# A change to a kernel

A Trainium2 kernel in raw Bass. Each change is traced through the code before it is run; then its result is given, and at the end why.

## The inputs

From the reference program:

~~~python
kernel_name = 'mk_hybrid_d1_jaxref_r8_90fca9'
~~~

The reference program's inputs, by name, type and shape:

~~~text
L0_attn_a_x: float32 [4, 1024, 128]
L0_attn_a_omega_proj_w: float32 [2016, 128]
L0_attn_a_omega_proj_b: float32 [2016]
L0_attn_a_omega_out_w: float32 [128, 64]
L0_attn_a_omega_out_b: float32 [128]
L0_attn_a_vq_proj_in_w: float32 [64, 128]
L0_attn_a_vq_proj_in_b: float32 [64]
L0_attn_a_vq_proj_out_w: float32 [128, 64]
L0_attn_a_vq_proj_out_b: float32 [128]
L0_attn_a_codebook: float32 [32, 64]
L0_attn_a_omega_mix: float32 []
L0_attn_a_vq_mix: float32 []
L0_attn_a_norm_w: float32 [128]
L0_attn_b_Wq: float32 [16, 8, 128]
L0_attn_b_bq: float32 [16, 8]
L0_attn_b_Wk: float32 [16, 8, 128]
L0_attn_b_bk: float32 [16, 8]
L0_attn_b_Wv: float32 [16, 8, 128]
L0_attn_b_bv: float32 [16, 8]
L0_attn_b_Wo: float32 [128, 128]
L0_attn_b_bo: float32 [128]
L0_ffn_router_w: float32 [8, 128]
L0_ffn_w1: float32 [8, 128, 256]
L0_ffn_w2: float32 [8, 256, 128]
~~~

## The kernel

This version passes the check below. Parts that the changes do not touch are left out, as marked.

~~~python
from contextlib import ExitStack
import concourse.bass as bass
from concourse import mybir
ALU = mybir.AluOpType
ACT = mybir.ActivationFunctionType
AX = mybir.AxisListType
F32 = mybir.dt.float32
F32R = mybir.dt.float32r
I32 = mybir.dt.int32
U32 = mybir.dt.uint32
SP, PE = mybir.EngineType.SP, mybir.EngineType.PE
P = 128
B, L, D = 4, 1024, 128
TPB = L // P
BLK = 512
NBLK = B * L // BLK
TPK = BLK // P
LNA = 4
# ... lines 19 to 21 left out
E, HID = 8, 256
CH = HID // P
H, DH = 16, 8
HG = 4
NG = H // HG
RB = 32
STEPS = 2 * TPB
BSTEPS = NG * STEPS
LN_EPS, RMS_EPS, NORM_EPS = 1e-5, 1e-6, 1e-12
# ... lines 31 to 33 left out
def ds(start, n):
    return bass.ds(start, n)
# ... lines 36 to 44 left out
RT = (2 * L + E * (P - 1)) // P
TG = 4
RGROUPS = -(-RT // TG)
PAIRS = -(-RT // 2)
GROUPS = B * NG
STEP0, STEP1 = -STEPS, GROUPS * STEPS
ACT_BANKS = 3
def act_task(s):
    G, kk = divmod(s, STEPS)
# ... lines 54 to 70 left out
    G, kk = divmod(s, STEPS)
# ... lines 72 to 81 left out
def bank_order():
    AR, DR = {}, {}
# ... lines 84 to 95 left out
def hybrid_layer(nc, a, out):
    AR, DR = bank_order()
    ctx = ExitStack()
    with ctx:
        def sb(name, shape, dt=F32):
            return ctx.enter_context(nc.sbuf_tensor(name, shape, dt))
# ... lines 102 to 113 left out
        SC = sb("SC", [P, 4096])
# ... lines 115 to 126 left out
        bqk = sb("bqk", [P, 2 * NG])
        nwb = sb("nwb", [P, D])
        cbb = sb("cbb", [P, D])
        small = sb("small", [P, 64])
        ones = sb("ones", [P, P])
# ... lines 132 to 144 left out
        qf = SC[:, 3072:4096].rearrange("p (u n) -> p u n", u=2)
# ... lines 146 to 168 left out
        st = sb("st", [P, LNA * TPK, 6])
        mv = sb("mv", [P, LNA * TPK, 2])
        ve = sb("ve", [P, LNA * TPK])
        rs = sb("rs", [P, LNA * TPK])
        mv2 = sb("mv2", [P, NBLK * TPK, 2])
        rs2 = sb("rs2", [P, NBLK * TPK])
        nt = sb("nt", [P, LNA * TPK])
# ... lines 176 to 182 left out
        ixfb = sb("ixfb", [P, TPB, 2])
        d2 = sb("d2", [P, TPB])
        ed2 = sb("ed2", [P, TPB])
# ... lines 186 to 192 stand in the diff
        upsum = sb("upsum", [P, E, E])
        ends = sb("ends", [P, E])
        firstr = sb("firstr", [P, E])
        place = sb("place", [P, TPB, E])
# ... lines 197 to 235 left out
        pad = sb("pad", [1, 1])
# ... lines 237 to 239 left out
        six = ps("six", [P, 6, BLK])
        big, s1 = six[:, 0:4], six[:, 4:6]
        sm = six[:, 2:6].rearrange("p (r a) n -> p r (a n)", a=2)
        acc = ps("acc", [P, BLK])
        misc = ps("misc", [P, BLK])
        act_banks = (six[:, 0, :], six[:, 1, :], misc[:])
        S = {n: sem(n) for n in (
            "x0_loaded", "x1_loaded", "x2_loaded", "x3_loaded", "cst_loaded", "w1_loaded", "w2_loaded",
            "wom_loaded", "vq_loaded", "attw_loaded", "wqk_loaded", "ub_loaded", "bu0_loaded", "bu1_loaded",
            "dve_step", "h_ready", "lnt_done", "ht_ready", "hlo_ready",
            "wqk_split", "pool_zeroed", "fills_done",
            "hm_ready", "vqp_done", "par_done", "par_taken", "ubt_done", "nn_ready", "om_done", "om_taken",
# ... lines 252 to 263 left out
        G_ = S.__getitem__
# ... lines 265 to 268 left out
        def low_count(kind, n):
            return sum(LN_BLOCKS[1:kind]) + n + 1
        def sparse_index(f, b):
            return B * f + b
# ... lines 273 to 279 left out
        def h_copied(kind, n):
            if ("ln", kind, n) in AR:
                return G_("act_taken"), AR["ln", kind, n] + 1
            return G_("ht_ready"), ln_beside(kind, n)
        def mx_taken(G, half):
            return G_("mx_ready"), 2 * G + half + 1
        def act_taken(*key):
# ... lines 287 to 291 left out
        def bank_a2(n):
            return six[:, n, :] if n < 6 else acc[:] if n == 6 else six[:, 3, :]
        line_bank, unit_bank = s1[:, 0, :], big[:, 2, :]
        def result_bank(n):
            return big[:, 3, :] if n % 2 else acc[:]
# ... lines 297 to 312 stand in the diff
            for b in range(B):
                sp.dma_start(x[:, b * L:(b + 1) * L], xv[:, b, :]).then_inc(x_loaded[b], 16)
# ... lines 315 to 329 left out
            for hv in range(2):
                if hv:
                    sp.wait_ge(G_("lnt_done"), NBLK)
# ... lines 333 to 340 left out
            for hv in range(2):
                sp.wait_ge(G_("par_taken"), 4 * (hv + 1))
                for b in range(B):
                    sp.dma_start(Ub[hv * 32:(hv + 1) * 32, b, :],
                                 par_buf[hv][b:b + 1, :].rearrange("o (i j) -> o i j", j=OD)
                                 ).then_inc(G_("ub_loaded"), 16)
            sp.wait_ge(G_("ub_loaded"), 32 * B)
# ... lines 348 to 352 left out
            def load_lines(f, b):
                n = sparse_index(f, b)
                sp.wait_ge(G_(f"sent{b}"), 16 * SEND * (f + 1))
                if n >= 2:
                    sp.wait_ge(G_("lines_turned"), RGROUPS * (n - 1))
# ... lines 358 to 390 left out
        def _(pl):
# ... lines 392 to 405 left out
            def send(f, b):
                n = sparse_index(f, b)
                pl.wait_ge(G_("dest_ready"), n + 1)
                if f == 0:
                    pl.wait_ge(G_(f"emptied{b}"), 16)
                for i in range(TPB):
                    for k in range(2):
                        pl.indirect_dma_start(xs[b], bass.IndirectOffsetOnAxis(ap=dest[:, b, k, i:i + 1], axis=0),
                                              hbs[:, b, i, :], None).then_inc(G_(f"sent{b}"), 16)
            def fetch(f, b, i):
                for k in range(2):
                    pl.indirect_dma_start(lines_back[b][:, k, i, :], None, yd[b],
                                          bass.IndirectOffsetOnAxis(ap=dest[:, b, k, i:i + 1], axis=0)
                                          ).then_inc(G_(f"back{b}{i // TPK}"), 16)
            def fetch_start(f, b):
                wait_kept(pl, f, b)
                for sent in ((0, 1), (), (2, 3), ())[b]:
                    pl.wait_ge(G_(f"sent{sent}"), 16 * SEND * (f + 1))
                if b == 3:
                    pl.wait_ge(G_("mixed"), 2 * sparse_index(f, 0) + 2)
            def fetch_batch(f, b):
                fetch_start(f, b)
                for i in range(TPB):
                    fetch(f, b, i)
            def residual_add(n):
                pl.wait_ge(G_("t_ready"), n + 1)
                pl.tensor_tensor(x[:, n * BLK:(n + 1) * BLK], x[:, n * BLK:(n + 1) * BLK], tA[:, n % 2, :],
                                 ALU.add).then_inc(G_("x1_ready"), 1)
            def low_part(kind, n):
                pl.wait_ge(*h_copied(kind, n))
                pl.tensor_tensor(hTl[:, ds((n % 4) * BLK, BLK)], hf_block(n), hTh[:, ds((n % 4) * BLK, BLK)]
                                 .bitcast(F32), ALU.subtract).then_inc(G_("hlo_ready"), 1)
# ... lines 438 to 440 left out
            for s, (hi, lo) in enumerate(((wqh, wql), (wkh, wkl))):
                pl.tensor_copy(hi[:], wq4[:, s]).then_inc(G_("wqk_split"), 1)
                pl.wait_ge(G_("wqk_split"), 2 * s + 1)
                pl.tensor_tensor(lo[:], wq4[:, s], hi[:].bitcast(F32), ALU.subtract).then_inc(G_("wqk_split"), 1)
            for n in range(6):
                residual_add(n)
            send(0, 0)
            for n in range(6, NBLK):
                residual_add(n)
            send(0, 1)
            pl.wait_ge(G_("wqk_split"), 4)
# ... lines 452 to 460 stand in the diff
                pl.tensor_tensor(xb, xb, cbb[:].rearrange("p (o c) -> p o c", o=1).broadcast_to([P, TPK, D]),
                                 ALU.add).then_inc(G_("x_biased"), 1)
            def group_values(g):
                v = Vst.rearrange("p (t h d) -> p t h d", t=TPB, d=DH)[:, :, HG * g:HG * (g + 1), :]
                pl.tensor_tensor(Vg[:, g % 2, :, :, 0:DH], v, one.broadcast_to([P, TPB, HG, DH]), ALU.mult).then_inc(G_("vg_ready"), 1)
            def split_out(G, task):
                if G == 0:
                    pl.wait_ge(G_("qkp_taken"), task + 1)
                else:
                    pl.wait_ge(*act_taken("proj", G, task))
# ... lines 471 to 475 left out
                pl.tensor_tensor(dst, qf[:, task % 2, :], tr[:, task % 2, :].bitcast(F32), ALU.add
                                 ).then_inc(G_("qk_split"), 1)
            link = Chain(pl, G_("pool_step"))
            def minus_max(G, half):
# ... lines 480 to 484 left out
                link(pl.tensor_tensor(mxr[:], mxc[:], mh[:, :, :, 24], ALU.add))
                pl.tensor_scalar(mh[:, :, :, 25], mxr[:], -1.0, None, ALU.mult).then_inc(G_("mx_ready"), 1)
            def shift_queries(G, half):
                pl.wait_ge(*act_taken("turn", G, half))
                qh = Q[:, G % NG, half * BLK:(half + 1) * BLK]
# ... lines 490 to 524 stand in the diff
                    group_values(g + 1)
                shift_queries(G, 1)
                if G + 2 < GROUPS:
                    split_out(G + 2, 1)
                if G + 1 < GROUPS:
# ... lines 530 to 538 stand in the diff
                if G + 1 < GROUPS:
                    shift_queries(G + 1, 0)
                if G + 2 < GROUPS:
                    split_out(G + 2, 3)
                if g == NG - 1 and b < B - 1:
                    pl.wait_ge(*act_taken("v", 2 * b + 3))
                    pl.wait_ge(G_("pv_done"), STEPS * G)
# ... lines 546 to 556 stand in the diff
            def ht_out(kind, n, guard=None):
                act.wait_ge(*h_turned(kind, n))
                if guard is not None:
                    act.wait_ge(*guard)
                ring = ("ln", kind, n) in AR
                bank = act_banks[AR["ln", kind, n] % ACT_BANKS] if ring else misc[:]
                act.activation(VH[:, ds(1024 + (n % 2) * BLK, BLK)], bank, ACT.Copy)
                act.activation(hTh[:, ds((n % 4) * BLK, BLK)], bank, ACT.Copy
                               ).then_inc(G_("act_taken" if ring else "ht_ready"), 1)
            for n in range(NBLK):
                act.wait_ge(G_("lnt_done"), ln_count(0, n))
                act.activation(hTa[:, n * BLK:(n + 1) * BLK], bank_a1(n), ACT.Copy,
                               accum_out=hsum[:, n:n + 1]).then_inc(G_("ht_ready"), 1)
            def square_sums(n):
                act.wait_ge(G_("a2_done"), n + 1)
                if n:
                    act.wait_ge(G_("a2_sq"), n)
                for i in range(TPK):
# ... lines 575 to 580 stand in the diff
                act.wait_ge(G_("rows_turned"), 2 * sparse_index(f, b) + u + 1)
                if f or b:
                    act.wait_ge(G_("lgs_done"), sparse_index(f, b))
                act.activation(hfs[:, u * BLK:(u + 1) * BLK], rows_bank(f, b), ACT.Copy).then_inc(G_("rows_stored"), 1)
            def second_weight(f, b):
                act.wait_ge(G_("d2_ready"), sparse_index(f, b) + 1)
                act.activation(ed2[:], d2[:], ACT.Exp).then_inc(G_("ed2_ready"), 1)
            def lines_out(f, b, g):
# ... lines 589 to 593 left out
                act.activation(hTs[:, n % 2, 0:w], line_bank[:, 0:w], ACT.Copy).then_inc(G_("lines_stored"), 1)
            def result_out(f, b, g):
# ... lines 596 to 600 left out
                act.activation(ys[:, n % 3, 0:w], result_bank(n)[:, 0:w], ACT.Copy).then_inc(G_("yg_stored"), 1)
# ... lines 602 to 608 left out
            def experts(f):
                lines_out(f, 0, 0)
                for s in range(PAIRS * B):
                    b, q = divmod(s, PAIRS)
                    if q % 2 == 0 and s + 2 < PAIRS * B:
                        lines_out(f, *divmod(s // 2 + 1, RGROUPS))
# ... lines 615 to 627 stand in the diff
                    square_sums(n)
                for u in range(2):
# ... lines 630 to 676 stand in the diff
                    return
                if task[0] == "v":
                    if task[1] >= 2 and task[1] % 2 == 0:
                        act.wait_ge(G_("vg_ready"), 2 * task[1])
                    act.activation(Vst[:, (task[1] % 2) * BLK:(task[1] % 2 + 1) * BLK], taken_bank(*task), ACT.Copy
                                   ).then_inc(G_("act_taken"), 1)
                elif task[0] == "proj":
                    proj_out(*task[1:])
                elif task[0] == "turn":
                    if 2 * task[1] + task[2]:
                        act.wait_ge(G_("q_shifted"), 2 * task[1] + task[2])
                    act.activation(turned[:], taken_bank(*task), ACT.Copy).then_inc(G_("act_taken"), 1)
                elif task[0] == "rows":
                    act.activation(oT2[:, task[2] * BLK:(task[2] + 1) * BLK], taken_bank(*task), ACT.Copy
                                   ).then_inc(G_("act_taken"), 1)
                else:
                    ht_out(2, task[2], lo_free(2, task[2]))
            def acc_out(i):
# ... lines 695 to 697 left out
                act.activation(accS, acc[:], ACT.Copy).then_inc(G_("acc_stored"), 1)
            for s in range(STEP0, STEP1):
# ... lines 700 to 703 left out
                for j in range(HG if s >= 0 else 0):
# ... lines 705 to 709 left out
                    act.activation(PB[:, s % 3, j, :], scores, ACT.Exp).then_inc(G_("act_taken"), 1)
                    if j == 2 and s % 8 == 1 and s > 1:
                        acc_out(s // 8 - 1)
                if s // STEPS == GROUPS - 1:
                    routed_late(s % STEPS)
# ... lines 715 to 721 stand in the diff
            link = Chain(dve, G_("dve_step"))
            def rsqrt(v, y, t):
                yi = y.bitcast(I32)
                link(dve.tensor_scalar(yi, v.bitcast(I32), 1, None, ALU.arith_shift_right))
                link(dve.tensor_scalar(yi, yi, -1.0, RSQRT_MAGIC, ALU.mult, ALU.add))
                for _ in range(3):
                    link(dve.tensor_tensor(t, y, y, ALU.mult))
                    link(dve.scalar_tensor_tensor(out=t, in0=t, scalar=-0.5, in1=v, op0=ALU.mult, op1=ALU.mult))
                    link(dve.scalar_tensor_tensor(out=y, in0=t, scalar=1.5, in1=y, op0=ALU.add, op1=ALU.mult))
            def ln_stats(n, tiles=TPK):
# ... lines 732 to 734 left out
                dve.memset(pad[:], 0.0)
                for i in range(tiles):
                    ins = dve.bn_aggr(mv[:, i, :], st[:, i, :])
                link(ins)
# ... lines 739 to 756 stand in the diff
                    ins = dve.tensor_scalar(dst[:, i, :], x[:, ds(n * BLK + i * D, D)], mean[:, c, 0:1],
                                            scale[:, c:c + 1], ALU.subtract, ALU.mult)
                ins.then_inc(G_("h_ready"), 1)
            def ln_norm(kind, n):
                if n:
                    dve.wait_ge(*h_turned(kind, n - 1))
                if kind == 2:
                    ln_apply(n, hb, n, mv2, rs2)
                else:
                    ln_apply(n, hb, 0)
# ... lines 767 to 774 left out
            for n in range(0, NBLK, LNA):
# ... lines 776 to 779 left out
                if n == LNA:
# ... lines 781 to 787 left out
                    dve.tensor_tensor(cbrow, s1[0:1, 1, 256:256 + D], row[0:1, 2, :], ALU.add
                                      ).then_inc(G_("cbr_taken"), 1)
                for k in range(LNA):
# ... lines 791 to 796 stand in the diff
            dve.tensor_copy(cbb[:], s1[:, 0, 0:D]).then_inc(G_("cbb_ready"), 1)
            dve.wait_ge(G_("ht_ready"), NBLK)
            dve.wait_ge(G_("cst_loaded"), 16)
            hs2 = hsum[:].rearrange("p (b u) -> p b u", u=2)
            link(dve.tensor_tensor(hm[:], hs2[:, :, 0], hs2[:, :, 1], ALU.add))
# ... lines 802 to 836 left out
            dve.tensor_tensor(vqT[:], vqT[:], vT[:], ALU.add).then_inc(G_("vq_ready"), 1)
# ... lines 838 to 862 left out
            def rms_norm(n, blocks):
                tiles = blocks * TPK
# ... lines 865 to 868 left out
                for k in range(blocks):
                    if n + k >= 2:
                        dve.wait_ge(G_("x1_ready"), n + k - 1)
# ... lines 872 to 877 left out
            def rows_stats(b, u):
                for i in range(TPK):
                    c = TPK * u + i
                    ins = dve.bn_stats(st[:, c, :], x[:, b * L + c * D:b * L + (c + 1) * D])
                return ins
            def rows_scale():
                link(dve.memset(pad[:], 0.0))
                for c in range(TPB):
                    ins = dve.bn_aggr(mv[:, c, :], st[:, c, :])
                link(ins)
                link(dve.tensor_scalar(ve[:, 0:TPB], mv[:, 0:TPB, 1], LN_EPS, None, ALU.add))
                ln_rsqrt(TPB)
            def rows_apply(f, b, u):
                for i in range(TPK):
                    c = TPK * u + i
                    ins = dve.tensor_scalar(hbs[:, b, c, :], x[:, b * L + c * D:b * L + (c + 1) * D],
                                            mv[:, c, 0:1], rs[:, c:c + 1], ALU.subtract, ALU.mult)
                ins.then_inc(G_("rows_ready"), 1)
            def batch_top_two(f, b):
                n = sparse_index(f, b)
                dve.wait_ge(G_("lgs_done"), n + 1)
                link(dve.tensor_copy(lgb[:], route_bank(f, b)[:, 64:64 + TPB * E].rearrange("p (t e) -> p t e", e=E)))
                for i in range(TPB):
                    ins = dve.max(m8b[:, i, :], lgb[:, i, :])
                link(ins)
                dve.tensor_tensor(d2[:], m8b[:, :, 1], m8b[:, :, 0], ALU.subtract).then_inc(G_("d2_ready"), 1)
                for i in range(TPB):
                    ins = dve.max_index(ixb[:, i, :], m8b[:, i, :], lgb[:, i, :])
                link(ins)
                link(dve.tensor_copy(ixfb[:], ixb[:, :, 0:2]))
                io = iota[:, 0:E].rearrange("p (o e) -> p o e", o=1).broadcast_to([P, TPB, E])
# ... lines 909 to 915 stand in the diff
                link(dve.tensor_scalar(eds2[:], ed2[:], 1.0, None, ALU.add))
                link(dve.reciprocal(pw[:, b, 0, :], eds2[:]))
                link(dve.tensor_tensor(pw[:, b, 1, :], ed2[:], pw[:, b, 0, :], ALU.mult))
            def batch_places(f, b):
                dve.wait_ge(G_("rank_done"), sparse_index(f, b) + 1)
                rank = route_bank(f, b)[:, 128:128 + TPB * E].rearrange("p (t e) -> p t e", e=E)
# ... lines 922 to 942 left out
            def add_results(f, b, u):
                dve.wait_ge(G_(f"back{b}{u}"), 16 * TPB * (f + 1))
                for k in range(2):
                    for i in range(TPK * u, TPK * (u + 1)):
                        xt = x[:, b * L + i * D:b * L + (i + 1) * D]
                        ins = dve.scalar_tensor_tensor(out=xt, in0=lines_back[b][:, k, i, :],
                                                       scalar=pw[:, b, k, i:i + 1], in1=xt, op0=ALU.mult, op1=ALU.add)
                    if k == 0:
                        link(ins)
                ins.then_inc(G_("mixed"), 1)
# ... lines 953 to 960 left out
            def rows(f, b):
                if f == 0:
                    dve.wait_ge(G_("x1_ready"), 2 * b + 2)
                rows_stats(b, 0)
                link(rows_stats(b, 1))
                rows_scale()
                for u in range(2):
                    rows_apply(f, b, u)
            def experts_begin():
                rms_norm(*RMS_GROUPS[0])
                rms_norm(*RMS_GROUPS[1])
                rows(0, 0)
                rms_norm(*RMS_GROUPS[2])
# ... lines 974 to 1019 stand in the diff
                    normalise(8 * B - 1, misc[:]).then_inc(G_("o_normed"), 1)
                elif e in (3, 4):
                    dve.wait_ge(G_("wo_done"), e - 2)
                    add_output(B - 1, e - 3, misc[:]).then_inc(G_("x_added"), 1)
# ... lines 1024 to 1050 left out
            def side_task(s):
# ... lines 1052 to 1054 left out
                slot = taken_slot(*task)[:, 0:BLK]
                if task[0] == "out":
                    normalise(task[1], slot).then_inc(G_("max_taken"), 1)
                else:
# ... lines 1059 to 1068 stand in the diff
                if s < STEP1 - STEPS:
                    maxima(s, 0)
                side_task(s)
# ... lines 1072 to 1077 left out
                if (G, kk) in late_results:
                    add_results(0, *late_results[G, kk])
                if (G, kk) in late_stats:
                    attention_stats(late_stats[G, kk])
                if (G, kk - 2) in late_stats:
# ... lines 1083 to 1091 stand in the diff
                    add_results(1, b, u)
        @block.tensor
        def _(pe):
            def ln_transpose(kind, n, bank):
                pe.wait_ge(G_("h_ready"), ln_count(kind, n))
                for i in range(TPK):
                    ins = pe.transpose(bank[:, i * P:(i + 1) * P], hb[:, i, :], ident)
                return ins
            pe.wait_ge(G_("cst_loaded"), 16)
            for n in range(NBLK):
# ... lines 1102 to 1106 left out
                ins.then_inc(G_("lnt_done"), 1)
                if n == LNA - 1:
# ... lines 1109 to 1114 left out
                    pe.matmul(s1[:, 0, 0:D], ones[0:1, :], cbrow, start=True, stop=True).then_inc(G_("cbb_done"), 1)
# ... lines 1116 to 1173 left out
            def turn_rows(f, b, u):
                n = 2 * sparse_index(f, b) + u
                pe.wait_ge(G_("rows_ready"), n + 1)
                if u or b:
                    pe.wait_ge(G_("rows_stored"), n)
                for i in range(TPK):
                    ins = pe.transpose(rows_bank(f, b)[:, i * P:(i + 1) * P], hbs[:, b, TPK * u + i, :], ident)
                ins.then_inc(G_("rows_turned"), 1)
            def batch_router(f, b):
                pe.wait_ge(G_("rows_stored"), 2 * sparse_index(f, b) + 2)
                if f or b:
                    pe.wait_ge(G_("dest_ready"), sparse_index(f, b))
                else:
                    pe.wait_ge(G_("t_ready"), 1)
                for i in range(TPB):
                    ins = pe.matmul(route_bank(f, b)[:, 64 + i * E:64 + (i + 1) * E], hfs[:, i * P:(i + 1) * P], rwf[:],
                                    start=True, stop=True)
                ins.then_inc(G_("lgs_done"), 1)
            def batch_rank(f, b):
# ... lines 1193 to 1219 stand in the diff
                n = PAIRS * sparse_index(f, b) + q
                group = RGROUPS * sparse_index(f, b) + q // 2
                pe.wait_ge(G_("lines_stored"), group + 1)
# ... lines 1223 to 1237 left out
            def lines_result(f, b, q):
# ... lines 1239 to 1241 left out
                if q % 2 == 0 and group >= 2:
                    pe.wait_ge(G_("yg_stored"), group - 1)
                if f and group == RGROUPS * B:
                    pe.wait_ge(G_("acc_stored"), 8 * B)
                for r in range(2 * q, min(RT, 2 * q + 2)):
                    for c in range(CH):
                        at = (r % 2 * CH + c) * P
                        ins = pe.matmul(result_bank(group)[:, r % TG * D:(r % TG + 1) * D], sqs[:, n % 3, at:at + P],
                                        w2f[:, ds(expert_at[b, r] + c * D, D)],
# ... lines 1251 to 1275 stand in the diff
            def experts_begin():
                for n in range(NBLK - 1):
                    second_rows(n)
                for u in range(2):
                    turn_rows(0, 0, u)
                pe.wait_ge(G_("wqk_loaded"), 48)
# ... lines 1282 to 1317 stand in the diff
                    turn_output(misc[:]).then_inc(G_("ot_done"), 1)
                elif e == 1:
                    pe.wait_ge(G_("o_normed"), 1)
                    output_transpose(0, misc[:]).then_inc(G_("obt_done"), 1)
                elif e == 2:
                    pe.wait_ge(G_("obt_stored"), 1)
                    output_transpose(1, misc[:]).then_inc(G_("obt_done"), 1)
                elif e == 3:
                    pe.wait_ge(G_("obt_stored"), 2)
                    output_times_wo(0, misc[:]).then_inc(G_("wo_done"), 1)
                elif e == 4:
                    pe.wait_ge(G_("x_added"), 1)
                    output_times_wo(1, misc[:]).then_inc(G_("wo_done"), 1)
                elif e == 5:
                    pe.wait_ge(G_("x_added"), 2)
            def project(G, task, bank):
                wh, wl = ((wkh, wkl), (wqh, wql))[task % 2]
                g, block = G % NG, 2 * (G // NG) + task // 2
                return three(bank, wh[:, g, :], wl[:, g, :], (block % 4) * BLK)
# ... lines 1337 to 1358 left out
            def free_bank(*key):
                n = AR[key]
                if n >= ACT_BANKS:
                    pe.wait_ge(G_("act_taken"), n - ACT_BANKS + 1)
# ... lines 1363 to 1368 left out
            def scores(s, j):
                G, kk = divmod(s, STEPS)
                u, t = divmod(kk, TPB)
                bank = free_bank("exp", s, j)
                if j == 0 and t == 0:
                    pe.wait_ge(G_("q_shifted"), 2 * G + u + 1)
                rows = slice(RB * j, RB * (j + 1))
                pe.matmul(bank, K[rows, G % NG, t * P:(t + 1) * P], Q[rows, G % NG, u * BLK:(u + 1) * BLK],
                          start=True, stop=True).then_inc(G_("act_filled"), 1)
            def first_pass(s, i):
# ... lines 1379 to 1383 left out
                for c in range(2):
                    j = (HG - 1) * c if i else 1 + c
                    rows = slice(RB * j, RB * (j + 1))
# ... lines 1387 to 1389 left out
            def times_values(s, half):
                G, kk = divmod(s, STEPS)
                t = kk % TPB
                if half == 0:
                    pe.wait_ge(*act_taken("exp", s, HG - 1))
# ... lines 1395 to 1404 left out
            def fill_for_act(s):
# ... lines 1406 to 1413 left out
                elif task[0] == "proj":
                    if task[2] in (0, 2) and task[1] % NG == 0:
                        pe.wait_ge(G_("hlo_ready"), low_count(2, 2 * (task[1] // NG) + task[2] // 2))
                    project(*task[1:], free_bank(*task)).then_inc(G_("act_filled"), 1)
# ... lines 1418 to 1420 left out
                else:
                    ln_transpose(task[1], task[2], free_bank(*task)).then_inc(G_("act_filled"), 1)
            def fill_for_max(s):
# ... lines 1424 to 1429 left out
                else:
                    pe.wait_ge(*act_taken("rows", task[1], 1))
# ... lines 1432 to 1438 stand in the diff
            first_pass(STEP0, 0)
            fill_for_max(STEP0)
# ... lines 1441 to 1469 left out
def kernel(**inputs):
# ... lines 1471 to 1494 left out
    rows = np.arange(P) % RB
# ... lines 1496 to 1522 left out
~~~

## The check

Each version is built for the chip and then run in the instruction-level simulator with its race detector on. The run must end, and the outputs must be finite and agree with the reference within bounds. A version can fail by a data race, a semaphore race, a deadlock, NaN or inf, wrong values, a read of memory that it has not written, or a refusal by the build. The simulator fills memory that was never written with NaN and refuses most reads of bytes that still belong to an earlier tile.

## Change 1, to the kernel above

~~~diff
--- before.py
+++ after.py
@@ -186,7 +186,7 @@
         eds2 = sb("eds2", [P, TPB])
         pw = sb("pw", [P, B, 2, TPB])
         hot = sb("hot", [P, 2, TPB, E])
-        both = sb("both", [P, TPB * E])
+        both = sb("both", [P, (TPB + 1) * E])
         upto = sb("upto", [P, E, E])
         tilesi = sb("tilesi", [P, E], I32)
         tilesf = sb("tilesf", [P, E])
@@ -297,16 +297,16 @@
         def route_bank(f, b):
             return six[:, 0, :] if f == 0 and b == 0 else s1[:, 1, :]
         def rows_bank(f, b):
-            return six[:, 3, :] if f and b < 3 else misc[:]
+            return six[:, 3, :] if f and b < 2 else misc[:]
         def pair_count(n):
             return PAIRS * (n // RGROUPS) + min(PAIRS, 2 * (n % RGROUPS) + 2)
         def wait_kept(engine, f, b):
             for k in range(3):
                 engine.wait_ge(G_(f"kept{k}"), 16 * RGROUPS // 3 * (sparse_index(f, b) + 1))
-        def first_bank(task):
-            return misc[:] if task % 2 else acc[:]
-        def routed_beside(f, b):
-            return (b + 2 if b < 2 else None) if f == 0 else 3 if b == 0 else None
+        def routed_beside(f, s):
+            for b, first in ((3, 0),) if f == 0 else ((2, 0), (3, 5)):
+                if 0 <= s - first <= 11:
+                    yield b, s - first
         @block.sync
         def _(sp):
             xv = a["x"].rearrange("b (p i) d -> p b (i d)", p=P)
@@ -452,9 +452,10 @@
             pl.memset(Vg[:], 0.0).then_inc(G_("pool_zeroed"), 1)
             pl.wait_ge(G_("pool_zeroed"), 1)
             pl.memset(Vg[:, :, :, :, DH:DH + 1], 1.0).then_inc(G_("pool_zeroed"), 1)
-            send(0, 2)
-            send(0, 3)
-            fetch_batch(0, 0)
+            for b in range(2, B):
+                send(0, b)
+            for b in range(2):
+                fetch_batch(0, b)
             def bias_block(n):
                 pl.wait_ge(G_("h_ready"), ln_count(2, n))
                 xb = x[:, ds(n * BLK, BLK)].rearrange("p (t c) -> p t c", c=D)
@@ -490,35 +491,30 @@
                 pl.tensor_tensor(qh, turned[:], qh.bitcast(F32), ALU.add).then_inc(G_("q_shifted"), 1)
             low_part(2, 0)
             low_part(2, 1)
+            fetch_start(0, 2)
+            for i in range(4):
+                fetch(0, 2, i)
             for t in range(4):
                 split_out(0, t)
+            for i in range(4, TPB):
+                fetch(0, 2, i)
+            fetch_batch(0, 3)
             pl.wait_ge(*act_taken("v", 1))
             pl.wait_ge(G_("pool_zeroed"), 2)
             group_values(0)
             for t in range(4):
                 split_out(1, t)
             pl.memset(MX, 0.0).then_inc(G_("mx_zeroed"), 1)
-            fetch_start(0, 1)
-            for i in range(4):
-                fetch(0, 1, i)
             minus_max(0, 0)
             pl.wait_ge(G_("cbb_ready"), 1)
             bias_block(0)
             bias_block(1)
-            for i in range(4, 7):
-                fetch(0, 1, i)
             shift_queries(0, 0)
-            fetch(0, 1, 7)
             minus_max(0, 1)
             for G in range(GROUPS):
                 b, g = divmod(G, NG)
                 if G + 2 < GROUPS:
                     split_out(G + 2, 0)
-                if b == 0:
-                    if g % 2 == 0:
-                        fetch_start(0, 2 + g // 2)
-                    for i in range(2):
-                        fetch(0, 2 + g // 2, 4 * (g % 2) + i)
                 if g < NG - 1:
                     if G:
                         pl.wait_ge(G_("pv_done"), STEPS * G)
@@ -530,9 +526,6 @@
                     minus_max(G + 1, 0)
                 if G + 2 < GROUPS:
                     split_out(G + 2, 2)
-                if b == 0:
-                    for i in range(2, 4):
-                        fetch(0, 2 + g // 2, 4 * (g % 2) + i)
                 if g < 2 and b < B - 1:
                     low_part(2, 2 * b + 2 + g)
                     bias_block(2 * b + 2 + g)
@@ -546,11 +539,9 @@
                     group_values(0)
                 if G + 1 < GROUPS:
                     minus_max(G + 1, 1)
-            for b in range(3):
+            for b in range(B):
                 send(1, b)
-            fetch_batch(1, 0)
-            send(1, 3)
-            for b in range(1, B):
+            for b in range(B):
                 fetch_batch(1, b)
         @block.scalar
         def _(act):
@@ -575,6 +566,20 @@
                     ins = act.activation(sqA[:, i * D:(i + 1) * D], bank_a2(n)[:, i * P:(i + 1) * P], ACT.Square,
                                          accum_out=ssq[:, n * TPK + i:n * TPK + i + 1])
                 ins.then_inc(G_("a2_sq"), 1)
+            bqs = small[:, 8:8 + NG]
+            def proj_out(G, task):
+                n = 4 * G + task
+                if n >= 2:
+                    act.wait_ge(G_("qk_split"), n - 1)
+                g, q = G % NG, task % 2
+                bias = bqs[:, g:g + 1] if q else bqk[:, NG + g:NG + g + 1]
+                if G == 0:
+                    act.wait_ge(G_("qkp_done"), task + 1)
+                    bank = misc[:]
+                else:
+                    bank = taken_bank("proj", G, task)
+                act.activation(qf[:, q, :], bank, ACT.Identity, bias=bias, scale=DH ** -0.5 if q else 1.0
+                               ).then_inc(G_("act_taken" if G else "qkp_taken"), 1)
             def lo_free(kind, n):
                 return G_("hlo_ready"), low_count(kind, n) - 2
             def rows_out(f, b, u):
@@ -615,13 +620,15 @@
                     square_pair(f, b, q)
                     if s % 2 and s >= 3:
                         result_out(f, *divmod((s - 3) // 2, RGROUPS))
-                    route = routed_beside(f, b)
-                    if route and q in (5, 6):
-                        rows_out(f, route, q - 5)
-                    elif route and q == 9:
-                        second_weight(f, route)
-                    elif not f and b == 3 and q == 11:
-                        ht_out(2, 0)
+                    for route, k in routed_beside(f, s):
+                        if k in (4, 5):
+                            rows_out(f, route, k - 4)
+                        elif k == 9:
+                            second_weight(f, route)
+                    if not f and (b, q) in ((2, 11), (3, 2)):
+                        ht_out(2, b - 2)
+                    elif not f and b == 3 and q in (3, 4, 5, 6):
+                        proj_out(0, q - 3)
                 result_out(f, B - 1, RGROUPS - 1)
             def experts_begin():
                 for n in range(NBLK - 1):
@@ -630,47 +637,28 @@
                     rows_out(0, 0, u)
                 square_sums(NBLK - 1)
                 second_weight(0, 0)
-                for u in range(2):
-                    rows_out(0, 1, u)
-                second_weight(0, 1)
-                act.wait_ge(G_("ub_loaded"), 32 * B)
-            def attention_begin():
+                for b in range(1, 3):
+                    for u in range(2):
+                        rows_out(0, b, u)
+                    second_weight(0, b)
                 act.wait_ge(G_("attw_loaded"), 64)
                 act.activation(bqs, bqk[:, 0:NG], ACT.Copy, scale=DH ** -0.5).then_inc(G_("qs_ready"), 1)
-                ht_out(2, 1)
                 act.wait_ge(G_("qs_ready"), 1)
-                for t in range(4):
-                    proj_out(0, t)
+                act.wait_ge(G_("ub_loaded"), 32 * B)
             def routed_late(kk):
-                if kk in (4, 5, 7, 8, 11, 12):
-                    i = (4, 5, 7, 8, 11, 12).index(kk)
-                    rows_out(1, i // 2, i % 2)
-                elif kk in (9, 13):
-                    second_weight(1, (kk - 9) // 4)
+                if kk in (5, 6, 9, 10):
+                    rows_out(1, kk // 9, (kk + 1) % 2)
+                elif kk in (11, 14):
+                    second_weight(1, kk // 14)
             def attention_end(e):
                 if e in (2, 3):
                     act.wait_ge(G_("obt_done"), e - 1)
                     act.activation(oT2[:, (e - 2) * BLK:(e - 1) * BLK], misc[:], ACT.Copy).then_inc(G_("obt_stored"), 1)
-            def proj_out(G, task):
-                n = 4 * G + task
-                if n >= 2:
-                    act.wait_ge(G_("qk_split"), n - 1)
-                g, q = G % NG, task % 2
-                bias = bqs[:, g:g + 1] if q else bqk[:, NG + g:NG + g + 1]
-                if G == 0:
-                    act.wait_ge(G_("qkp_done"), task + 1)
-                    bank = first_bank(task)
-                else:
-                    bank = taken_bank("proj", G, task)
-                act.activation(qf[:, q, :], bank, ACT.Identity, bias=bias, scale=DH ** -0.5 if q else 1.0
-                               ).then_inc(G_("act_taken" if G else "qkp_taken"), 1)
             def taken_bank(*key):
                 act.wait_ge(G_("act_filled"), AR[key] + 1)
                 return act_banks[AR[key] % ACT_BANKS]
-            bqs = small[:, 8:8 + NG]
             experts_begin()
             experts(0)
-            attention_begin()
             def side_task(s):
                 task = act_task(s)
                 if task is None:
@@ -715,7 +703,6 @@
             acc_out(8 * B - 1)
             for e in range(6):
                 attention_end(e)
-            second_weight(1, 2)
             experts(1)
         @block.vector
         def _(dve):
@@ -739,18 +726,16 @@
                 link(dve.tensor_scalar(ve[:, 0:tiles], mv[:, 0:tiles, 1], LN_EPS, None, ALU.add))
             def ln_rsqrt(tiles=TPK):
                 rsqrt(ve[:, 0:tiles], rs[:, 0:tiles], nt[:, 0:tiles])
-            def attention_stats(n):
-                tiles = slice(TPK * n, TPK * (n + 1))
-                for i in range(TPK):
-                    ins = dve.bn_stats(st[:, i, :], x[:, ds(n * BLK + i * D, D)])
+            def attention_stats(b):
+                rows_stats(b, 0)
+                link(rows_stats(b, 1))
+                link(dve.memset(pad[:], 0.0))
+                for c in range(TPB):
+                    ins = dve.bn_aggr(mv2[:, TPB * b + c, :], st[:, c, :])
                 link(ins)
-                dve.memset(pad[:], 0.0)
-                for i in range(TPK):
-                    ins = dve.bn_aggr(mv2[:, TPK * n + i, :], st[:, i, :])
-                link(ins)
-                link(dve.tensor_scalar(ve[:, 0:TPK], mv2[:, tiles, 1], LN_EPS, None, ALU.add))
-            def attention_rsqrt(n):
-                rsqrt(ve[:, 0:TPK], rs2[:, TPK * n:TPK * (n + 1)], nt[:, 0:TPK])
+                link(dve.tensor_scalar(ve[:, 0:TPB], mv2[:, TPB * b:TPB * (b + 1), 1], LN_EPS, None, ALU.add))
+            def attention_rsqrt(b):
+                rsqrt(ve[:, 0:TPB], rs2[:, TPB * b:TPB * (b + 1)], nt[:, 0:TPB])
             def ln_apply(n, dst, k, mean=mv, scale=rs):
                 for i in range(TPK):
                     c = k * TPK + i
@@ -791,6 +776,7 @@
                     if n:
                         dve.wait_ge(G_("lnt_done"), n + k - LNA + 1)
                     ln_apply(n + k, hbA[:, k], k)
+            dve.memset(both[:, TPB * E:(TPB + 1) * E], 0.0)
             dve.tensor_tensor(upto[:], iota[:, 0:E].rearrange("p (e o) -> p e o", o=1).broadcast_to([P, E, E]),
                               iota[:, 0:E].rearrange("p (o e) -> p o e", o=1).broadcast_to([P, E, E]), ALU.is_ge)
             dve.wait_ge(G_("cbb_done"), 1)
@@ -909,7 +895,7 @@
                 for k in range(2):
                     ins = dve.tensor_tensor(hot[:, k], io, ixfb[:, :, k:k + 1].broadcast_to([P, TPB, E]), ALU.is_equal)
                 link(ins)
-                dve.tensor_tensor(both[:].rearrange("p (t e) -> p t e", e=E), hot[:, 0], hot[:, 1], ALU.add
+                dve.tensor_tensor(both[:, 0:TPB * E].rearrange("p (t e) -> p t e", e=E), hot[:, 0], hot[:, 1], ALU.add
                                   ).then_inc(G_("both_ready"), 1)
             def batch_weights(f, b):
                 dve.wait_ge(G_("ed2_ready"), sparse_index(f, b) + 1)
@@ -974,46 +960,63 @@
                 batch_top_two(0, 0)
                 batch_weights(0, 0)
                 batch_places(0, 0)
+                rows(0, 1)
                 rms_norm(*RMS_GROUPS[3])
-                rows(0, 1)
                 batch_top_two(0, 1)
+                rows(0, 2)
                 batch_places(0, 1)
                 batch_weights(0, 1)
+                batch_top_two(0, 2)
+                batch_places(0, 2)
+                batch_weights(0, 2)
             def experts(f):
                 for s in range(PAIRS * B):
                     b, q = divmod(s, PAIRS)
                     relu_pair(f, b, q)
-                    route = routed_beside(f, b)
-                    if route and q in (0, 1):
-                        if q == 0 and f == 0:
-                            dve.wait_ge(G_("x1_ready"), 2 * route + 2)
-                        link(rows_stats(route, q))
-                    elif route and q == 2:
-                        rows_scale()
-                    elif route and q in (3, 4):
-                        rows_apply(f, route, q - 3)
-                    elif route and q == 8:
-                        batch_top_two(f, route)
-                    elif route and q == 10:
-                        batch_places(f, route)
-                    elif route and q == 11:
-                        batch_weights(f, route)
-                    elif b == 3 and q in (6, 7):
-                        add_results(f, 0, q - 6)
-                    elif not f and b == 3 and q in (8, 10):
-                        attention_stats((q - 8) // 2)
-                    elif not f and b == 3 and q in (9, 11):
-                        attention_rsqrt((q - 9) // 2)
-                        if q == 9:
-                            ln_norm(2, 0)
+                    for route, k in routed_beside(f, s):
+                        if k == 0:
+                            if f == 0:
+                                dve.wait_ge(G_("x1_ready"), 2 * route + 2)
+                            rows_stats(route, 0)
+                            link(rows_stats(route, 1))
+                        elif k == 1:
+                            rows_scale()
+                        elif k == 2:
+                            for u in range(2):
+                                rows_apply(f, route, u)
+                        elif k == 7:
+                            batch_top_two(f, route)
+                        elif k == 10:
+                            batch_places(f, route)
+                        elif k == 11:
+                            batch_weights(f, route)
+                    if f:
+                        if b == 3 and q in (3, 4):
+                            add_results(1, 0, q - 3)
+                    elif b == 2 and q in (7, 8):
+                        add_results(0, 0, q - 7)
+                    elif b == 2 and q == 9:
+                        attention_stats(0)
+                    elif b == 2 and q == 10:
+                        attention_rsqrt(0)
+                        ln_norm(2, 0)
+                    elif b == 3 and q == 1:
+                        ln_norm(2, 1)
+                    elif b == 3 and q in (4, 5):
+                        add_results(0, 1, q - 4)
+                    elif b == 3 and q == 7:
+                        attention_stats(1)
+                    elif b == 3 and q == 8:
+                        attention_rsqrt(1)
             def routed_late(kk):
-                if kk in (0, 2, 6):
-                    rows(1, (0, 2, 6).index(kk))
-                elif kk in (4, 8, 12):
-                    batch_top_two(1, kk // 4 - 1)
-                    batch_places(1, kk // 4 - 1)
-                    if kk < 12:
-                        batch_weights(1, kk // 4 - 1)
+                if kk in (0, 2):
+                    rows(1, kk // 2)
+                elif kk in (7, 12):
+                    batch_top_two(1, kk // 12)
+                elif kk == 10:
+                    batch_places(1, 0)
+                elif kk == 13:
+                    batch_weights(1, 0)
             def attention_end(e):
                 if e == 0:
                     dve.wait_ge(G_("ot_done"), 1)
@@ -1059,10 +1062,8 @@
                     add_output(task[1], task[2], slot).then_inc(G_("max_taken"), 1)
             experts_begin()
             experts(0)
-            ln_norm(2, 1)
-            late_stats = {(0, 1): 2, (0, 9): 3, (2, 9): 4, (3, 9): 5, (4, 9): 6, (5, 9): 7}
-            late_results = {(-1, 14): (1, 0), (-1, 15): (1, 1), (1, 4): (2, 0), (2, 4): (2, 1), (3, 4): (3, 0),
-                            (4, 4): (3, 1)}
+            late_stats = {(2, 4): 2, (4, 9): 3}
+            late_results = {(-1, 13): (2, 0), (0, 4): (2, 1), (2, 9): (3, 0), (3, 4): (3, 1)}
             for s in range(STEP0, STEP1):
                 G, kk = divmod(s, STEPS)
                 b, g = divmod(G, NG)
@@ -1083,9 +1084,10 @@
                     attention_rsqrt(late_stats[G, kk - 2])
                 if G == GROUPS - 1:
                     routed_late(kk)
+            batch_places(1, 1)
+            batch_weights(1, 1)
             for e in range(6):
                 attention_end(e)
-            batch_weights(1, 2)
             experts(1)
             for b in range(1, B):
                 for u in range(2):
@@ -1193,27 +1195,27 @@
                 pe.wait_ge(G_("both_ready"), sparse_index(f, b) + 1)
                 if f == 0 and b == 0:
                     pe.wait_ge(G_("tri_ready"), 1)
-                rank, all_lines = route_bank(f, b)[:, 128:128 + TPB * E], route_bank(f, b)[:, 192:192 + E]
+                rank = route_bank(f, b)[:, 128:128 + (TPB + 1) * E]
                 pe.matmul(rank, tri[:], both[:], start=True, stop=False, skip_group_check=True)
-                for d in range(1, TPB):
-                    pe.matmul(rank[:, d * E:], ones[:], both[:, 0:(TPB - d) * E], start=False, stop=(d == TPB - 1),
-                              skip_group_check=True)
-                for i in range(TPB):
-                    ins = pe.matmul(all_lines, ones[:], both[:, i * E:(i + 1) * E], start=(i == 0), stop=(i == TPB - 1))
+                for d in range(1, TPB + 1):
+                    ins = pe.matmul(rank[:, d * E:], ones[:], both[:, 0:(TPB + 1 - d) * E], start=False, stop=(d == TPB),
+                                    skip_group_check=True)
                 ins.then_inc(G_("rank_done"), 1)
             expert_at = {}
-            def turn_lines(f, b, g):
-                n = RGROUPS * sparse_index(f, b) + g
+            def find_experts(f, b, g):
                 pe.wait_ge(G_("tw_ready"), sparse_index(f, b) + 1)
-                pe.wait_ge(G_(f"line{g}"), 16 * (sparse_index(f, b) + 1))
-                if n:
-                    pe.wait_ge(G_("lines_stored"), n)
                 _, experts = nc.values_load_multi_w_load_instructions(
                     tw[0:1, b, TG * g:min(RT, TG * (g + 1))], engines=[PE], min_val=0, max_val=HID * (E - 1),
                     skip_runtime_bounds_check_because="VectorE bounds each of them when it writes them")
                 for i, at in enumerate(experts):
+                    expert_at[b, TG * g + i] = at
+            def turn_lines(f, b, g):
+                n = RGROUPS * sparse_index(f, b) + g
+                pe.wait_ge(G_(f"line{g}"), 16 * (sparse_index(f, b) + 1))
+                if n:
+                    pe.wait_ge(G_("lines_stored"), n)
+                for i in range(min(TG, RT - TG * g)):
                     r = TG * g + i
-                    expert_at[b, r] = at
                     ins = pe.transpose(line_bank[:, i * P:(i + 1) * P], lines_in[b][:, r, :], ident)
                 ins.then_inc(G_("lines_turned"), 1)
             def lines_hidden(f, b, q):
@@ -1251,25 +1253,37 @@
                                         start=(c == 0), stop=(c == CH - 1))
                 ins.then_inc(G_("yp_done"), 1)
             def experts(f):
+                find_experts(f, 0, 0)
                 turn_lines(f, 0, 0)
+                find_experts(f, 0, 1)
                 for s in range(PAIRS * B):
                     b, q = divmod(s, PAIRS)
                     if q % 2 == 0 and s + 2 < PAIRS * B:
                         turn_lines(f, *divmod(s // 2 + 1, RGROUPS))
+                    elif q % 2 and s + 3 < PAIRS * B:
+                        find_experts(f, *divmod((s + 3) // 2, RGROUPS))
                     lines_hidden(f, b, q)
                     if s:
                         units_turned(f, *divmod(s - 1, PAIRS))
                     if s >= 2:
                         lines_result(f, *divmod(s - 2, PAIRS))
-                    route = routed_beside(f, b)
-                    if route and q in (5, 6):
-                        turn_rows(f, route, q - 5)
-                    elif route and q == 7:
-                        batch_router(f, route)
-                    elif route and q == 9:
-                        batch_rank(f, route)
-                    elif not f and b == 3 and q == 11:
-                        ln_transpose(2, 0, misc[:]).then_inc(G_("lnt_done"), 1)
+                    for route, k in routed_beside(f, s):
+                        if k in (4, 5):
+                            turn_rows(f, route, k - 4)
+                        elif k == 7:
+                            batch_router(f, route)
+                        elif k == 10:
+                            batch_rank(f, route)
+                    if not f and (b, q) in ((2, 11), (3, 2)):
+                        ln_transpose(2, b - 2, misc[:]).then_inc(G_("lnt_done"), 1)
+                    elif not f and b == 3 and q in (3, 4, 5, 6):
+                        if q == 3:
+                            pe.wait_ge(G_("wqk_split"), 4)
+                        if q in (3, 5):
+                            pe.wait_ge(G_("hlo_ready"), low_count(2, q // 4))
+                        if q > 3:
+                            pe.wait_ge(G_("qkp_taken"), q - 3)
+                        project(0, q - 3, misc[:]).then_inc(G_("qkp_done"), 1)
                 units_turned(f, B - 1, PAIRS - 1)
                 for q in (PAIRS - 2, PAIRS - 1):
                     lines_result(f, B - 1, q)
@@ -1282,36 +1296,22 @@
                 batch_router(0, 0)
                 second_rows(NBLK - 1)
                 batch_rank(0, 0)
-                for u in range(2):
-                    turn_rows(0, 1, u)
-                batch_router(0, 1)
-                batch_rank(0, 1)
+                for b in range(1, 3):
+                    for u in range(2):
+                        turn_rows(0, b, u)
+                    batch_router(0, b)
+                    batch_rank(0, b)
                 pe.wait_ge(G_("w1_loaded"), 16)
                 pe.wait_ge(G_("w2_loaded"), 16)
-            def attention_begin():
-                pe.wait_ge(*h_copied(2, 0))
-                ln_transpose(2, 1, misc[:]).then_inc(G_("lnt_done"), 1)
-                pe.wait_ge(G_("wqk_split"), 4)
-                for t in range(4):
-                    if t % 2 == 0:
-                        pe.wait_ge(G_("hlo_ready"), low_count(2, t // 2))
-                    if t == 0:
-                        pe.wait_ge(G_("yg_stored"), RGROUPS * B - 1)
-                    elif t == 1:
-                        pe.wait_ge(*h_copied(2, 1))
-                    else:
-                        pe.wait_ge(G_("qkp_taken"), t - 1)
-                    project(0, t, first_bank(t)).then_inc(G_("qkp_done"), 1)
             def routed_late(kk):
-                if kk in (3, 4, 6, 7, 10, 11):
-                    i = (3, 4, 6, 7, 10, 11).index(kk)
-                    if i == 0:
+                if kk in (4, 5, 8, 9):
+                    if kk == 4:
                         pe.wait_ge(*max_taken("max", STEP1 - STEPS - 1, 1))
-                    turn_rows(1, i // 2, i % 2)
-                elif kk in (5, 9, 13):
-                    batch_router(1, (kk - 5) // 4)
-                elif kk in (8, 12, 15):
-                    batch_rank(1, kk // 4 - 2 if kk < 15 else 2)
+                    turn_rows(1, kk // 8, kk % 2)
+                elif kk in (7, 12):
+                    batch_router(1, kk // 12)
+                elif kk in (10, 15):
+                    batch_rank(1, kk // 15)
             def attention_end(e):
                 if e == 0:
                     pe.wait_ge(G_("acc_stored"), 8 * B)
@@ -1432,7 +1432,6 @@
                     output_times_wo(task[2], free_slot(*task)).then_inc(G_("max_filled"), 1)
             experts_begin()
             experts(0)
-            attention_begin()
             pe.wait_ge(G_("rlp_done"), PAIRS * B)
             pe.wait_ge(G_("yg_stored"), RGROUPS * B)
             pe.wait_ge(G_("qkp_taken"), 4)
~~~

### Trace

1. Hunks in order.
- `both` grows to 72 columns (+32 bytes).
- `rows_bank` sends (1,2) to `misc`. `first_bank` goes. `routed_beside` becomes a generator over `s`.
- Pool: sends, fetches, `low_part` and `split_out` are reordered.
- ACT: `proj_out` moves up and reads `misc` for G=0. `ht_out(2,0)` and `ht_out(2,1)` move to (2,11) and (3,2), and the projections to (3,3..6). `routed_late` handles batches 0 and 1.
- DVE: `attention_stats` works per batch over `mv2`/`rs2`. A memset fills the tail of `both`. The routing, norm and result slots move.
- PE: `batch_rank` folds the totals into `rank`. `find_experts` is split off. Transposes and projections move into `experts`. `attention_begin` goes with its waits: `h_copied(2,0)`, `yg_stored`, `h_copied(2,1)`, `hlo_ready`, `qkp_taken`, `wqk_split`.

2. Constants: RT = (2048 + 8·127)//128 = 3064//128 = 23. So RGROUPS = 6, PAIRS = 12, and `experts` runs s = 0..47. (2,11) is s=35, (3,2) is s=38 and (3,3) is s=39.

3. `batch_rank`: `rank` is columns 128..199, 72 wide. The first matmul writes all 72 with start=True, and its last 8 come from the zeroed tail of `both`. Step d adds `both[:, 0:(9-d)*8]` at column 8d. At d=1 that is 64 columns at 8, at d=4 it is 40 at 32, and at d=8 it is 8 at 64. Columns 192..199 receive tiles 7, 6, ..., 0 once each, which is the total that `all_lines` held. Is the tail written first? DVE's `both[:, TPB * E:...]` memset precedes every `both_ready` increment on that engine, with many chained operations between. The values agree.

4. Routing beside experts(0): batch 3 has k = s. DVE does stats at 0, scale at 1, apply at 2, top two at 7, places at 10 and weights at 11. PE turns rows at 4 and 5, runs the router at 7 and the rank at 10. `turn_rows` waits `rows_stored` ≥ n, so the second half does not overwrite `misc` before ACT copies it.

5. Beside experts(1): batch 2 starts at s=0 and batch 3 at s=5. Does batch 3 clobber `mv`/`rs`? Batch 2 applies at s=2, and batch 3 takes stats into `st` at 5 and scales at 6. `d2`/`ed2`: batch 2 weights come at s=11 and batch 3 top two at s=12. `hfs`: ACT's batch 3 copy at s=9 waits `lgs_done` ≥ 6+1 = 7, supplied by the batch 2 router at s=7. `route_bank`: the batch 3 router at s=12 waits `dest_ready` ≥ 7, from batch 2 places at s=10. These hold.

6. Pool in phase 0: `fetch_batch(0, 1)` waits for batch 1's kept results, which are produced around s=25. `low_part(2, 0)` then waits for ACT's copy at s=35. PE's project at s=39 needs that low part, and Pool needs nothing later than s=35 to give it. `fetch_start(0, 2)` comes after both low parts, so PE's s=41 wait for `low_count(2, 1)` forms no cycle. `split_out(0,0)` follows the first half of batch 2's fetches. ACT's `proj_out(0,2)` at s=41 waits `qk_split` ≥ 1, and batch 2's results finish before that. No deadlock is visible here.

7. DVE stats: batch 0 results are added at (2,7..8), stats at (2,9), rsqrt at (2,10), then `ln_norm(2, 0)`. Batch 2 results are at (-1,13) and (0,4), stats at (2,4). Batch 3 results are at (2,9) and (3,4), stats at (4,9). All are in order.

8. `misc` at s=35: PE's `ln_transpose(2, 0, misc[:])`. Its previous reader was `rows_out(0,3,1)` at ACT s=5, copied long before. DVE's `h_ready` and the `lines_stored` waits carry the order.

9. `misc` at s=38: PE writes `ln_transpose(2, 1, misc[:])`. Can ACT still be reading block 0? `lines_hidden(3,2)` waits `lines_stored` ≥ 18+1+1 = 20. Group 19 is stored by ACT's `lines_out` at s=36, after `ht_out(2,0)` at s=35. ScalarE is strict FIFO, so this closes even without `h_copied(2,0)`.

10. `misc` at s=39: PE issues `project(0, 0, misc[:])`. ACT's `ht_out(2, 1)` at s=38 reads `misc` twice, into `VH` and into `hTh`. Which PE wait covers those reads?
- `wqk_split` ≥ 4 is Pool's weight split, unrelated.
- `hlo_ready` ≥ `low_count(2, 3//4)` = `low_count(2, 0)` is met by `low_part(2,0)`, which waits only for block 0's copy.
- `if q > 3` skips the `qkp_taken` wait at q=3.
- `lines_hidden(3,3)` prints `lines_stored` ≥ 20, a store from ACT s=36.
- No `turn_lines` runs at odd s.
- `lines_result(3,1)` has q odd, so its `yg_stored` wait is skipped.

11. Could the left-out waits in `lines_hidden`, `units_turned` or `lines_result` close it? They would have to rest on the increment of `ht_out(2,1)` itself or on an ACT increment issued after it, meaning s=39 or later. The first there is `square_pair(3,3)`, which consumes pair 39, begun by this very `lines_hidden`. The calls that follow handle pairs 38 and 37, whose squares ACT makes before `ht_out(2,1)`. Those lines are not printed, but the pipeline leaves nothing fitting.

12. The removed code held exactly this edge. Task 0 used `acc`, and task 1, the first into `misc`, ran `pe.wait_ge(*h_copied(2, 1))`. In the new code block 1's copy is awaited only through `low_count(2, 1)` at q=5, two projections too late. At s=39 PE goes from the transpose through the calls for pairs 39, 38 and 37 to a write of `misc`, while ACT may still be at `square_pair(3,2)` or inside its two 512-column copies. Both use the same bank and all quadrants. The Trainium skill's PSUM page says a TensorE write and a ScalarE read on one bank and quadrant must be semaphore-guarded.

13. Later projections: at q=4, 5 and 6 PE waits `qkp_taken` ≥ 1, 2 and 3, each from ACT's read of the previous task, so `misc` is safe there. `proj_out` uses `bqs` after `qs_ready`. Its closure over the later `taken_bank` is not reached for G=0.

14. `find_experts` loads four PE registers one group earlier. Register pressure rises a little; nothing printed shows a refusal.

15. Weighing: the rank fold, the routing slots and the fetch order hold. The unordered pair is ACT's read of `misc` in `ht_out(2, 1)` against PE's `project(0, 0, misc[:])`. A race detector should report this pair whatever the timing. If the copy actually loses, block 1 would also be wrong, but the race would be met first. The forecast is a data race on the `misc` bank.

Verdict before the run: it fails with a data race (chance of passing: 14 in 100).

### Result

The version failed with a data race.

~~~text
RaceCondition: Single-core race (core 0)
READ(x) without proper synchronization with prior op WRITE(x) which is DVE instruction #612, but this READ is only synchronized with DVE instructions through #611.
Prior Instruction I-6207 : DVE TensorScalarPtr wait:S[dve_step]>=248 out=[dt.float32@x_set+512:[[4096, 128], [1, 128]]] in=[dt.float32@hbs_set+1536:[[4096, 128], [1, 128]], dt.float32@pw_set+12:[[64, 128], [1, 1]], dt.float32@x_set+512:[[4096, 128], [1, 128]]] op0=AluOpType.mult reverse0=False op1=AluOpType.add reverse1=False apply_transpose=False is_tensor_scalar_addr=False is_scalar_tensor_tensor=True is_tensor_tensor_scan=False negate_second_output=False 
Current Instruction I-6218 : DVE BNStats out=[dt.float32@st_set+24:[[96, 128], [1, 6]]] in=[dt.float32@x_set+512:[[4096, 128], [1, 128]]] 
Prior Instruction Traceback:
  File
~~~

## Trying a fix

The message names another pair than the trace. Its prior write, DVE #612, is `x` from element 512 with `pw` at 12: `add_results(0, 0, 1)`, k = 1, i = 4. The read is `BNStats` into `st` at 24, c = 4, in `rows_stats(0, 1)`. The last `link` before it follows k = 0, hence coverage only through #611. The change set this off by making `attention_stats(0)` read both halves at (2,9), right after the second half's results at (2,8); formerly links lay between. Batch 1 has the same shape at (3,5) and (3,7). Waiting on `mixed`, raised once per half in batch order, for 2b + 2 serves every call, the late ones too. The message is cut at its traceback. Steps 10 and 12 name a second slip: `project(0, 0, misc[:])` lacks the removed `h_copied(2, 1)` wait, restored here.

~~~diff
--- before.py
+++ after.py
@@ -728,4 +728,5 @@
                 rsqrt(ve[:, 0:tiles], rs[:, 0:tiles], nt[:, 0:tiles])
             def attention_stats(b):
+                dve.wait_ge(G_("mixed"), 2 * b + 2)
                 rows_stats(b, 0)
                 link(rows_stats(b, 1))
@@ -1279,4 +1280,5 @@
                     elif not f and b == 3 and q in (3, 4, 5, 6):
                         if q == 3:
+                            pe.wait_ge(*h_copied(2, 1))
                             pe.wait_ge(G_("wqk_split"), 4)
                         if q in (3, 5):
~~~

`mixed` reaches 2b + 2 only with the last result of batch b, issued earlier on the same queue, so the reads become ordered without a deadlock. At s=39 PE waits for ACT's copy at s=38 after issuing `units_turned` for pair 38 and `lines_result` for pair 37, so that copy can be reached. The main risk is a further fault hidden by the first, likely in buffers or banks whose definitions are left out, since `proj_out` now runs inside `experts`. Chance of passing: 68 in 100.

The patched version failed with a data race.

~~~text
RaceCondition: Single-core race (core 0)
WRITE(ed2) without proper synchronization with prior op READ(ed2) which is DVE instruction #1572, but this WRITE is only synchronized with DVE instructions through #1559.
Prior Instruction I-7985 : DVE TensorScalarPtr wait:S[ed2_ready]>=5 out=[dt.float32@eds2_set:[[8, 128], [1, 8]]] in=[dt.float32@ed2_set:[[8, 128], [1, 8]], 1] op0=AluOpType.add reverse0=False op1=AluOpType.bypass reverse1=False apply_transpose=False is_tensor_scalar_addr=False is_scalar_tensor_tensor=False is_tensor_tensor_scan=False negate_second_output=False  update:S[dve_step]++1
Current Instruction I-4894 : ACT Activation wait:S[d2_ready]>=6 out=[dt.float32@ed2_set:[[8, 128], [1, 8]]] in=[dt.float32@d2_set:[[8, 128], [1, 8]], 0, 1, 0] func=ActivationFunctionType.Exp  update:S[ed2_ready]++1
  Fi
~~~

### A second try, on top of the first

The first fault is gone: the `x` read after `add_results` is no longer reported, and a later one, hidden by it, now shows. The message, cut at its traceback, names ACT's `Exp` into `ed2` after `d2_ready` ≥ 6, against DVE #1572, the read of `ed2` after `ed2_ready` ≥ 5. They are `second_weight(1, 1)` at kk 14 and `batch_weights(1, 0)`, which the change put at kk 13. The sixth `d2_ready` comes from `batch_top_two(1, 1)` at kk 12, so it covers DVE only through #1559. That top two also rewrites `d2` before DVE has waited for ACT's read behind the fifth `ed2_ready`. The repair can issue the weights before the next top two, as elsewhere: placing them first at kk 12 orders both buffers without a new semaphore. Step 5 checked this order only beside `experts(1)`.

~~~diff
--- before.py
+++ after.py
@@ -1014,9 +1014,9 @@
                     rows(1, kk // 2)
                 elif kk in (7, 12):
+                    if kk == 12:
+                        batch_weights(1, 0)
                     batch_top_two(1, kk // 12)
                 elif kk == 10:
                     batch_places(1, 0)
-                elif kk == 13:
-                    batch_weights(1, 0)
             def attention_end(e):
                 if e == 0:
~~~

The sixth `d2_ready` now follows both DVE reads of `ed2` on one queue, and the fifth `ed2_ready` is awaited before `d2` is rewritten. DVE waits at kk 12 for ACT's kk 11, whose input was ready at kk 7; the kernel before the change let DVE wait at kk 4 for ACT's kk 9, so a deadlock is unlikely. Batches 2 and 3 already place weights first. What remains is the rest of the last phase, not yet shown clean. Chance of passing: 77 in 100.

The patched version passed the check.

The run confirms that both reported pairs are ordered (the patched version was not run on a chip). For `ed2` that is a cure; for `x` the wait likely only quiets the check, as said below. The `h_copied(2, 1)` wait was tested by no run alone, and the case for it rests partly on left-out lines. At kk=12 `batch_top_two(1, 1)` now stands behind the wait for ACT's `second_weight(1, 0)`. The late calls of `attention_stats` may get a wait they did not need.

## Why change 1 failed

The rule comes from the first message: program order on DVE does not synchronise a read with an earlier write. Before the change the stats were split: at (3,8) the links of the later results covered block 0, and by (3,10) the links of `attention_stats(0)` and `attention_rsqrt(0)` covered block 1.

The Trainium skill's VectorE page agrees that a same-engine read-after-write needs more than the DRAIN, but measured that one intervening DVE op removes the staleness. Other tiles' ops lie between the first pair, so likely only the checker objects there.

The second pair crosses engines: of its own queue's work, an increment covers nothing issued after it. Formerly `batch_weights(1, 0)` ran at kk=4 and the next top two at kk=8.

The trace in hindsight. The forecast of a data race was right, but by a wrong cause: no run reported step 10's `misc` pair. Step 7 is false: "All are in order" took queue order for completion, and `attention_stats(0)` at (2,9) had no wait for `mixed` = 2. Step 15 is false: the first race met is on `x`, and "the routing slots" do not hold, since the second run reported `ed2` there. The second try also suspected `d2`, which `batch_top_two(1, 1)` rewrote at kk=12, before DVE's own kk=13 wait that covers ACT's read. The second run did not report that pair, although ACT's reported write waits for the increment that this rewrite raises, so other lines, such as PE's waits for `act_taken`, may already have ordered it. In the patched version the `ed2` and `d2` pairs are ordered by the printed lines, and the `misc` pair by `h_copied(2, 1)`.

Step 11 rested on left-out lines. Step 12 is false where it says that block 1's copy is awaited only at q=5: the wait for `qkp_taken` ≥ 1 at q=4 covers it too, since ACT issues `proj_out(0, 0)` after `ht_out(2, 1)`. Only the projection at q=3 lacked a wait. Step 14's "one group earlier" is false: `find_experts` for group 2 runs at s=1, where `turn_lines` loaded it at s=2, which is one pair earlier. Step 9 stands on the printed lines.

To carry over. When a rescheduling merges per-block reads into one per-batch read on VectorE, check that an increment raised by the last writer or by a compute instruction after it on its queue (here `mixed`, or a link) is awaited, or that an explicit drain stands, before each tile is read, and list which intermediate links had covered the old split. When it moves a consumer behind the next producer's increment, check that the buffer's next writer still waits for that consumer.
